# A change to a kernel

A Trainium2 kernel in raw Bass. Each change is traced through the code before it is run; then its result is given, and at the end why.

## The inputs

From the reference program:

~~~python
kernel_name = 'mk_conv_attn_hybrid_d2_conv_nchw128_r2_0a0b21'
~~~

The reference program's inputs, by name, type and shape:

~~~text
x: float32 [8, 64, 32, 32]
L0_conv_w_off1: float32 [18, 64, 3, 3]
L0_conv_b_off1: float32 [18]
L0_conv_w_dc1: float32 [64, 64, 3, 3]
L0_conv_g1: float32 [64]
L0_conv_beta1: float32 [64]
L0_conv_m1: float32 [64]
L0_conv_v1: float32 [64]
L0_conv_w_off2: float32 [18, 64, 3, 3]
L0_conv_b_off2: float32 [18]
L0_conv_w_dc2: float32 [64, 64, 3, 3]
L0_conv_g2: float32 [64]
L0_conv_beta2: float32 [64]
L0_conv_m2: float32 [64]
L0_conv_v2: float32 [64]
L1_attn_Wq: float32 [512, 64]
L1_attn_Wk: float32 [512, 64]
L1_attn_Wv: float32 [512, 64]
L1_attn_Wu: float32 [64, 512]
L1_attn_bu: float32 [64]
L1_ffn_gate_w: float32 [32, 64]
L1_ffn_gate_b: float32 [32]
L1_ffn_weight1: float32 [32, 65, 256]
L1_ffn_weight2: float32 [32, 257, 64]
~~~

## The kernel

This version passes the check below. Parts that the changes do not touch are left out, as marked.

~~~python
import concourse.bass as bass
from concourse import mybir
from contextlib import ExitStack
import numpy as np
F32 = mybir.dt.float32
F16 = mybir.dt.float16
BF16 = mybir.dt.bfloat16
I32 = mybir.dt.int32
U16 = mybir.dt.uint16
ALU = mybir.AluOpType
ACT = mybir.ActivationFunctionType
AX = mybir.AxisListType
NIMG, C, H, W = 8, 64, 32, 32
PAIRS = NIMG // 2
P = 128
PIX = H * W
TAPS = 9
NOFF = 2 * TAPS
PADR, PADC = 1, 1
HP, WP = H + 2 * PADR, W + 2 * PADC
BANK = 512
EPS_BN = 1e-5
REACHES = [2, 2]
NLOAD = 16 * 9
HALVES, HALF_ROWS = 2, H // 2
TILE_ROWS, TILE_COLS = 4, 8
TR, TC = H // TILE_ROWS, W // TILE_COLS
GUARD = 4
SLOTS, HY_SLOTS = 3, 3
IMAGES = [[0, 2, 1, 3], [5, 7, 4, 6]]
PARTS = 12
ROW_COORD, ROW_MOD, ROW_ONE, ROWS_OFF = 12, 13, 19, 20
OFF_HEAD, OFF_TAIL = 16, 160
MARGIN = 4
FIRST_BANK = 4
OUT_ROWS = 12
VERSIONS, NEAR_VERSIONS = 17, 15
COPIED_FROM, ADDED_FROM = 1, 2
def group_rows(g, axis):
    return slice(32 * (2 * g + axis), 32 * (2 * g + axis) + ROWS_OFF)
class Conv:
    pass
def coords(n):
    tile_row, tap = divmod(n, TAPS)
    return [("x", tap, tile_row), ("y", tap, tile_row)]
FIRST_WEIGHTED = [("w", ky, part, 0) for ky in range(3) for part in range(2)][0:5]
FIRST_COORDS = [("x", tap, -1) for tap in range(3)] + coords(0) + coords(1) + [("x", tap, -1) for tap in range(3, 6)]
AHEAD = 2
STEP_WEIGHTED = {0: (2, 1, 0), 4: (0, 0, 1), 5: (0, 1, 1), 6: (1, 0, 1), 7: (1, 1, 1), 8: (2, 0, 1)}
def step_items(tile_row, tap):
    items = coords(TAPS * tile_row + tap + AHEAD)
    if tap in STEP_WEIGHTED:
        ky, part, later = STEP_WEIGHTED[tap]
        items.append(("w", ky, part, tile_row + later))
    return items
BEFORE_LOOP = len(FIRST_WEIGHTED) + len(FIRST_COORDS)
PER_ROW = sum(len(step_items(0, tap)) for tap in range(TAPS))
ITEMS = FIRST_WEIGHTED + FIRST_COORDS + [
    item for tile_row in range(TR) for tap in range(TAPS) for item in step_items(tile_row, tap)]
EMPTIED_AT = {item: k + 1 for k, item in enumerate(ITEMS)}
assert PER_ROW % 2 == 0
def slot_banks(m, k):
    return m.ps[:, FIRST_BANK + 2 * (k % 2):FIRST_BANK + 2 * (k % 2) + 2, :]
def window(cv):
    return TILE_ROWS + 2 * cv.reach, TILE_COLS + 2 * cv.reach, 2 - cv.reach
def near_columns(cv, c, kx):
    _, cols, ahead = window(cv)
    at = TILE_COLS * c + ahead - 2 * kx
    first = max(at, 0)
    return first, min(at + cols, W) - first, first - at
def weighted_near(nc, m, cv, k, ky, part):
    for col in (2 * part, 2 * part + 1):
        for half in range(2):
            for g in range(2):
                image = IMAGES[g][2 * half]
                rows = slice(C * (image % 2), C * (image % 2) + C)
                last = nc.tensor.matmul(
                    m.ps[C * half:C * half + C, FIRST_BANK + 2 * (k % 2) + g, (col % 2) * 192:(col % 2) * 192 + 192],
                    m.stage[rows, col, 2 * g:2 * g + 2, :].rearrange("p a n -> p (a n)"),
                    cv.w_dc[rows, 3 * ky:3 * ky + 3, :], start=True, stop=True, skip_group_check=True)
    last.then_inc(cv.filled, 1)
def columns_near(nc, m, cv, k, tap, row, n):
    rows, cols, ahead = window(cv)
    kx = tap % 3
    for late in range(2):
        wide = 2 * cv.reach if late else TILE_COLS
        first = MARGIN + row * W + ahead - 2 * kx + TILE_COLS * late
        for g in range(2):
            part = group_rows(g, 1)
            src = m.near_off[part, tap, first:first + n * W].rearrange("p (r c w) -> p r c w", c=TC, w=TILE_COLS)
            dst = slot_banks(m, k)[:, g, 0:n * TC * cols].rearrange("p (r c w) -> p r c w", c=TC, w=cols)
            last = nc.tensor.matmul(dst[:, :, :, TILE_COLS * late:TILE_COLS * late + wide],
# ... lines 93 to 95 left out
def rows_near(nc, m, cv, k, tap):
    n = window(cv)[0]
    for g in range(2):
        part = group_rows(g, 0)
        last = nc.tensor.matmul(slot_banks(m, k)[:, g, 0:n * W], m.near_sel[part, tap // 3, :],
                                m.near_off[part, tap, MARGIN:MARGIN + n * W], start=True, stop=True,
                                skip_group_check=True)
    last.then_inc(cv.filled, 1)
def first_row(cv, tap):
    return window(cv)[2] - 2 * (tap // 3)
def s_rows(m, cv, n):
    rows, cols, _ = window(cv)
    return m.s[:, n % SLOTS, 0:rows * 2 * TC * cols].rearrange("p (r g n) -> p r g n", g=2, n=TC * cols)
def sampler_pe(nc, pe, m, cv):
    old = 2 * cv.reach
    for k, item in enumerate(FIRST_COORDS, len(FIRST_WEIGHTED)):
        kind, tap, tile_row = item
        pe.wait_ge(cv.emptied, k - 1)
        pe.wait_ge(cv.off_near, tap + 1)
        if kind == "y":
            rows_near(nc, m, cv, k, tap)
# ... lines 117 to 120 left out
    with pe.Fori(0, TR) as i:
        k = BEFORE_LOOP
        for t in range(TAPS):
            tap = (t + AHEAD) % TAPS
            pe.wait_ge(cv.emptied, i * PER_ROW + (k - 1))
            pe.wait_ge(cv.off_near, i * TAPS + (t + AHEAD + 1))
            columns_near(nc, m, cv, k, tap, old, TILE_ROWS)
            k += 1
# ... lines 129 to 136 left out
            n = window(cv)[0]
            r0 = TILE_ROWS + first_row(cv, t)
            pe.wait_ge(cv.s_ready, i * (2 * TAPS) + (2 * t + 2))
            for col in range(TC):
# ... lines 141 to 162 left out
def x_block(m, cv, tap, tile_row, first=0, n=TILE_ROWS):
    cols = TC * window(cv)[1]
    at = m.hx_near[:, tile_row % 2, tap, 0:TILE_ROWS * 2 * cols]
    return at.rearrange("p (r g n) -> p r g n", g=2, n=cols)[:, first:first + n, :, :]
def y_rows(m, cv, n):
    rows = window(cv)[0]
    return m.hy_near[:, n % HY_SLOTS, GUARD:GUARD + rows * 2 * W].rearrange("p (r g c) -> p r g c", g=2, c=W)
def weighted_act(nc, act, m, cv, k, ky, part):
    act.wait_ge(cv.filled, k + 1)
    nc.scalar.copy(m.yk[:, ky, :, 2 * part:2 * part + 2, :].rearrange("p g a n -> p g (a n)"),
                   slot_banks(m, k)[:, :, 0:384]).then_inc(cv.emptied, 1)
def columns_act(nc, act, m, cv, k, tap, tile_row):
    act.wait_ge(cv.filled, k + 1)
    n = 2 * cv.reach if tile_row < 0 else TILE_ROWS
    block = x_block(m, cv, tap, tile_row, TILE_ROWS - n, n).rearrange("p r g n -> p g r n")
    cols = TC * window(cv)[1]
    nc.scalar.activation(block, slot_banks(m, k)[:, :, 0:n * cols].rearrange("p g (r n) -> p g r n", n=cols), ACT.Abs
                         ).then_inc(cv.emptied, 1)
def rows_act(nc, act, m, cv, k, n):
    act.wait_ge(cv.filled, k + 1)
    if n >= HY_SLOTS:
        act.wait_ge(cv.s_ready, 2 * (n - HY_SLOTS) + 2)
    rows = window(cv)[0]
    nc.scalar.activation(y_rows(m, cv, n).rearrange("p r g c -> p g r c"),
                         slot_banks(m, k)[:, :, 0:rows * W].rearrange("p g (r c) -> p g r c", c=W), ACT.Abs,
                         bias=m.row_bias[:, n // TAPS:n // TAPS + 1]).then_inc(cv.emptied, 1)
def item_act(nc, act, m, cv, k):
    kind, a, b = ITEMS[k][0:3]
    if kind == "x":
        if b > 0:
            act.wait_ge(cv.s_ready, 2 * (TAPS * (b - 1) + a) + 2)
        columns_act(nc, act, m, cv, k, a, b)
    elif kind == "y":
        rows_act(nc, act, m, cv, k, TAPS * b + a)
    else:
        if ITEMS[k][3]:
            act.wait_ge(cv.sampled, TAPS * (ITEMS[k][3] - 1) + 3 * a + 3)
        weighted_act(nc, act, m, cv, k, a, b)
def out_rows(m, first, n):
    return m.ps[:, 0:PAIRS, first * W:(first + n) * W]
def sum_rows(m, first, n):
    return m.tokens[:, :, first * W:(first + n) * W]
def sampler_act(nc, act, m, cv):
    k = len(FIRST_WEIGHTED)
    for _ in FIRST_COORDS:
        item_act(nc, act, m, cv, k)
        k += 1
    for tile_row in range(TR):
        for t in range(TAPS):
            if t == 2 and tile_row >= 2:
                cv.rows_act(act, tile_row - 2)
            for kind, *_ in step_items(tile_row, t):
                if t == TAPS - 1 and kind == "w" and tile_row < TR - 1:
                    act.wait_ge(cv.sampled, TAPS * (tile_row + 1))
                    first, n = (TILE_ROWS, 2 * TILE_ROWS) if tile_row == 0 else (2 * TILE_ROWS, TILE_ROWS)
                    at = TILE_ROWS * (tile_row - 1) + first
                    nc.scalar.copy(sum_rows(m, at, n), out_rows(m, first, n)).then_inc(cv.copied, 1)
                item_act(nc, act, m, cv, k)
                k += 1
    cv.last_act(act)
def sampler_dve(nc, dve, m, cv):
    rows, cols, ahead = window(cv)
    old = 2 * cv.reach
    hat = (1.0, 1.0, ALU.min, ALU.subtract)
    def hats(n):
        tile_row, tap = divmod(n, TAPS)
        dve.wait_ge(cv.emptied, EMPTIED_AT["x", tap, tile_row])
        x = x_block(m, cv, tap, tile_row)
        nc.vector.tensor_scalar(x, x, *hat).then_inc(cv.hats, 1)
        dve.wait_ge(cv.emptied, EMPTIED_AT["y", tap, tile_row])
        y = y_rows(m, cv, n)
        nc.vector.tensor_scalar(y, y, *hat).then_inc(cv.hats, 1)
    def weights(n):
        tile_row, tap = divmod(n, TAPS)
        if n >= SLOTS:
            dve.wait_ge(cv.sampled, n - SLOTS + 1)
        dve.wait_ge(cv.hats, 5 if n == 0 else 6 + 2 * n + 2)
        for first, count, x in ((0, old, x_block(m, cv, tap, tile_row - 1, TILE_ROWS - old, old)),
                                (old, TILE_ROWS, x_block(m, cv, tap, tile_row))):
            y = m.hy_near[:, n % HY_SLOTS, GUARD + first * 2 * W + ahead - 2 * (tap % 3):]
            y = bass.AP(y.tensor, y.offset, [y.ap[0], [W, 2 * count], [TILE_COLS, TC], [1, cols]])
            dst = s_rows(m, cv, n)[:, first:first + count, :, :]
            nc.vector.tensor_tensor(dst.rearrange("p r g (a c) -> p (r g) a c", a=TC), y,
                                    x.rearrange("p r g (a c) -> p (r g) a c", a=TC), ALU.mult).then_inc(cv.s_ready, 1)
    nc.vector.tensor_copy(m.prime[:, 0:1], m.b_off[:, 0:1]).then_inc(cv.copied, COPIED_FROM)
    nc.vector.tensor_copy(m.prime[:, 1:2], m.b_off[:, 0:1]).then_inc(cv.added, ADDED_FROM)
    def first_hats(taps):
        for tap in taps:
            dve.wait_ge(cv.emptied, EMPTIED_AT["x", tap, -1])
            x = x_block(m, cv, tap, -1, TILE_ROWS - old, old)
            nc.vector.tensor_scalar(x, x, *hat).then_inc(cv.hats, 1)
    first_hats(range(3))
    hats(0)
    dve.wait_ge(cv.cleared, 1)
    for n in range(TR * TAPS):
        if n + 1 < TR * TAPS:
            hats(n + 1)
        if n == 0:
            first_hats(range(3, 6))
        if n % TAPS == 0 and n // TAPS >= 2:
            below = n // TAPS - 1
            dve.wait_ge(cv.sampled, n)
            dve.wait_ge(cv.copied, COPIED_FROM + below + 1)
            first = TILE_ROWS * (below - 1)
            nc.vector.tensor_tensor(sum_rows(m, first, 2 * TILE_ROWS), sum_rows(m, first, 2 * TILE_ROWS),
                                    out_rows(m, 0, 2 * TILE_ROWS), ALU.add).then_inc(cv.added, 1)
            cv.rows_dve(dve, below - 1)
        weights(n)
    dve.wait_ge(cv.sampled, TR * TAPS)
    dve.wait_ge(cv.copied, COPIED_FROM + TR - 1)
    first = TILE_ROWS * (TR - 2)
    for pr in range(PAIRS):
        part = m.tokens[:, pr, first * W:H * W]
        nc.vector.tensor_tensor(part, part, m.ps[:, pr, 0:2 * TILE_ROWS * W], ALU.add).then_inc(cv.added, 1)
    cv.last_dve(dve)
def sampler_pool(nc, pool, m, cv):
    rows = window(cv)[0]
    for half in range(HALVES):
        pool.wait_ge(cv.moved[half], MOVES)
    for n in range(TR * TAPS + AHEAD):
        tile_row, tap = divmod(n, TAPS)
        if tile_row:
            pool.wait_ge(cv.filled, EMPTIED_AT["y", tap, tile_row - 1])
        at = OFF_HEAD + tap * PIX + (TILE_ROWS * tile_row + first_row(cv, tap)) * W - MARGIN
        size = rows * W + 2 * MARGIN
        nc.gpsimd.tensor_copy(m.near_off[:, tap, 0:size], m.off_flat[:, at:at + size]).then_inc(cv.off_near, 1)
        if tap == AHEAD - 1 and tile_row:
            pool.wait_ge(cv.filled, EMPTIED_AT["w", 2, 1, tile_row - 1])
            stage_pool(nc, m, cv, min(tile_row, TR - 1))
def stage_pool(nc, m, cv, tile_row):
    for pr in range(PAIRS):
        src = cv.src[:, pr, :].rearrange("p (r c) -> p r c", c=WP)
        rows = src[:, PADR + TILE_ROWS * tile_row:PADR + TILE_ROWS * (tile_row + 1), PADC:PADC + W]
        nc.gpsimd.tensor_copy(m.stage[:, :, pr, :].rearrange("p a (r c) -> p a r c", c=TILE_COLS),
                              rows.rearrange("p r (a c) -> p a r c", c=TILE_COLS)).then_inc(cv.staged, 1)
ALL_SLOTS, RING = 2, 4
def weighted_all(nc, pe, m, cv, count, tile_row, part, ky):
    if count >= RING:
        pe.wait_ge(cv.all_emptied, count - RING + 2)
    for col in (2 * part, 2 * part + 1):
        for j in range(4):
            for g in range(2):
                image = IMAGES[g][j]
                rows = slice(C * (image % 2), C * (image % 2) + C)
                last = nc.tensor.matmul(
                    m.ps[32 * j:32 * j + 32, FIRST_BANK + (count + g) % RING, (col % 2) * 192:(col % 2) * 192 + 192],
                    m.tiled[rows, image // 2, tile_row, col, :], cv.w_dc[rows, 3 * ky:3 * ky + 3, :], start=True, stop=True, skip_group_check=True)
                if col % 2 and j == 3:
                    last.then_inc(cv.all_filled, 1)
def columns_all(nc, pe, m, cv, count, h, tap, col):
    pe.wait_ge(cv.all_emptied, count - RING + 2)
    for g in range(2):
        rows = group_rows(g, 1)
        nc.tensor.matmul(m.ps[:, FIRST_BANK + (count + g) % RING, :],
                         m.sel[rows, (TILE_COLS * col - 2 * (tap % 3) + 4) // 2, :],
                         m.off[rows, tap, HALF_ROWS * W * h:HALF_ROWS * W * (h + 1)],
                         start=True, stop=True, skip_group_check=True).then_inc(cv.all_filled, 1)
def rows_all(nc, pe, m, cv, count, h, tap, tile_row):
    pe.wait_ge(cv.all_emptied, count - RING + 2)
    for g in range(2):
        rows = group_rows(g, 0)
        nc.tensor.matmul(m.ps[:, FIRST_BANK + (count + g) % RING, :],
                         m.sel[rows, (TILE_ROWS * tile_row - 2 * (tap // 3) + 4) // 2, :],
                         m.off[rows, tap, HALF_ROWS * W * h:HALF_ROWS * W * (h + 1)],
                         start=True, stop=True, skip_group_check=True).then_inc(cv.all_filled, 1)
def clear_out(nc, pe, m, cv, h):
    for bank in range(PAIRS):
        if h:
            pe.wait_ge(cv.finished, bank + 1)
        nc.tensor.matmul(m.ps[:, bank, :], m.zeros[:, 0:P], m.zeros[:, :], start=True, stop=True,
                         skip_group_check=True)
def ring_bank(m, count):
    return m.ps[:, FIRST_BANK + count % RING, :]
def all_pe(nc, pe, m, cv):
    count, n = 0, 0
    pe.wait_ge(cv.tiled, TILED)
    pe.wait_ge(cv.emptied, len(FIRST_WEIGHTED))
    for half in range(HALVES):
        pe.wait_ge(cv.moved[half], MOVES)
    for h in range(HALVES):
        clear_out(nc, pe, m, cv, h)
        for tap in range(TAPS):
# ... lines 345 to 367 left out
def all_act(nc, act, m, cv):
    count, n = 0, 0
    for h in range(HALVES):
        for tap in range(TAPS):
            if tap % 3 == 0:
# ... lines 373 to 399 left out
def all_dve(nc, dve, m, cv):
    count, n, made = 0, 0, 0
    for h in range(HALVES):
        for tap in range(TAPS):
            if tap % 3 == 0:
# ... lines 405 to 435 left out
    for half in range(HALVES):
# ... lines 437 to 453 left out
def offsets_act(nc, act, m, cv):
    for bank in range(4):
        act.wait_ge(cv.off_in_psum, bank // 2 + 1)
        nc.scalar.activation(m.off32[:, bank, :], m.ps[:, bank, :], ACT.Identity,
                             bias=m.b_off[:, cv.k:cv.k + 1]).then_inc(cv.off_ready, 1)
        nc.scalar.activation(m.parts[:, bank, 0, :], m.ps[:, bank, :], ACT.Identity,
                             bias=m.b_off[:, cv.k:cv.k + 1]).then_inc(cv.off_ready, 1)
    for k in range(len(FIRST_WEIGHTED)):
        item_act(nc, act, m, cv, k)
def offsets_dve(nc, dve, m, cv):
    for bank in range(4):
# ... lines 465 to 468 left out
        if bank == 3:
            dve.wait_ge(cv.max_ready, 4)
            nc.vector.tensor_reduce(m.abs_max[:, 4:5], m.abs_max[:, 0:4], AX.X, ALU.max).then_inc(cv.max_ready, 1)
        dve.wait_ge(cv.off_ready, 2 * bank + 2)
        dve.wait_ge(cv.max_ready, bank + 1)
# ... lines 474 to 479 left out
TILED = HALVES * PAIRS * TC
def tiles_pool(nc, pool, m, cv):
    for h in range(HALVES):
        for pr in range(PAIRS):
            src = cv.src[:, pr, :].rearrange("p (r c) -> p r c", c=WP)
            for col in range(TC):
                part = src[:, PADR + HALF_ROWS * h:PADR + HALF_ROWS * (h + 1),
                           PADC + TILE_COLS * col:PADC + TILE_COLS * (col + 1)]
                nc.gpsimd.tensor_copy(m.tiled[:, pr, TR // 2 * h:TR // 2 * (h + 1), col, :].rearrange(
                    "p a (r c) -> p a r c", c=TILE_COLS), part.rearrange("p (a r) c -> p a r c", r=TILE_ROWS)
                    ).then_inc(cv.tiled, 1)
def offsets_sp(nc, sp, m, cv):
    for half in range(HALVES):
        for g in range(2):
            sp.wait_ge(cv.split, 3 * (2 * half + g + 1))
            for j in range(4):
                sp.dma_start(cv.scratch[half, g, :, j, :, :].rearrange("k t n -> t k n"),
                             m.parts[32 * j:32 * j + NOFF, 2 * half + g, :, :]).then_inc(cv.bounced[half][g], 16)
        for g in range(2):
            sp.wait_ge(cv.bounced[half][g], 64)
            for axis in range(2):
                r = 32 * (2 * g + axis)
                sp.dma_start(m.off[r:r + PARTS, :, half * BANK:(half + 1) * BANK],
                             cv.scratch[half, g, :, :, TAPS * axis:TAPS * (axis + 1), :].rearrange("k j t n -> (k j) t n")
                             ).then_inc(cv.moved[half], 16)
MOVES = 4 * 16
CONV1_LOADS = 16 * 10
HEADS, WINDOW, TQ = 8, 32, 32
HG = 2
H4 = HEADS // HG
KEYS = TQ + WINDOW
TILES = P // TQ
BLOCKS = PIX // P
EPS_LN = 1e-5
STATS = 2 * PIX // P
MASK_SCALE, MASKED = 32768.0, -65504.0
# ... lines 516 to 543 left out
    def square(pr):
        act.wait_ge(ln.centred, pr + 1)
        if pr >= 2:
            act.wait_ge(ln.squares_summed, pr - 1)
        nc.scalar.activation(ln.square[:, pr % 2, :, :], ln.xt[pr], ACT.Square).then_inc(ln.squared, 1)
# ... lines 549 to 565 left out
def norm_dve(nc, dve, m, ln):
    def over_channels(stat):
        return stat.rearrange("p (b a) -> p b a", a=2).unsqueeze(3).to_broadcast([P, PIX // P, 2, C])
    def centre(pr):
        turned = m.ps[:, 4 * (pr % 2):4 * (pr % 2) + 2, :].rearrange("p a n -> p (a n)").rearrange(
            "p (b a c) -> p b a c", a=2, c=C)
        dve.wait_ge(ln.turned, pr + 1)
        nc.vector.tensor_reduce(ln.mean[:, pr, :].rearrange("p (b a) -> p b a", a=2), turned, AX.X, ALU.add
                                ).then_inc(ln.summed, 1)
        dve.wait_ge(ln.summed, pr + 1)
        nc.vector.tensor_scalar(ln.mean[:, pr, :], ln.mean[:, pr, :], 1.0 / C, None, ALU.mult
                                ).then_inc(ln.mean_ready, 1)
        dve.wait_ge(ln.mean_ready, pr + 1)
        nc.vector.tensor_tensor(ln.xt[pr].rearrange("p b (a c) -> p b a c", a=2), turned,
                                over_channels(ln.mean[:, pr, :]), ALU.subtract).then_inc(ln.centred, 1)
    def variance(pr):
        dve.wait_ge(ln.squared, pr + 1)
        nc.vector.tensor_reduce(ln.squares[:, pr, :].rearrange("p (b a) -> p b a", a=2),
                                ln.square[:, pr % 2, :, :].rearrange("p b (a c) -> p b a c", a=2), AX.X, ALU.add
                                ).then_inc(ln.squares_summed, 1)
    def invert(pr):
        dve.wait_ge(ln.std_ready, pr + 1)
        nc.vector.reciprocal(ln.rstd[:, pr, :], ln.rstd[:, pr, :]).then_inc(ln.rstd_ready, 1)
# ... lines 589 to 595 left out
    invert(PAIRS - 1)
def norm_pool(nc, pool, m, ln):
    for pr in range(PAIRS):
        pool.wait_ge(ln.rstd_ready, pr + 1)
        x = ln.xt[pr].rearrange("p b (a c) -> p b a c", a=2)
        nc.gpsimd.tensor_tensor(x, x, ln.rstd[:, pr, :].rearrange("p (b a) -> p b a", a=2).unsqueeze(3).to_broadcast(
            [P, PIX // P, 2, C]), ALU.mult).then_inc(ln.scaled, 1)
TURN_AHEAD, SCORES_AHEAD, QUERIES_AHEAD = 1, 2, 3
ALL_BLOCKS = PAIRS * BLOCKS
def attention_pe(nc, pe, m, at):
    def queries(i, b, hg):
        if b:
            pe.wait_ge(at.g_ready, (i * BLOCKS + b - 1) * 2 + hg + 1)
        first = WINDOW + b % BLOCKS * P
        for h in range(H4):
            last = nc.tensor.matmul(m.ps[:, hg, h * P:(h + 1) * P], at.a_heads[:, hg * H4 + h, :],
                                    at.xh[:, bass.ds(i + b // BLOCKS, 1), first:first + P], start=True, stop=True)
        last.then_inc(at.g_in_psum, 1)
# ... lines 614 to 628 left out
    def turn_keys(i, b):
        if b:
            pe.wait_ge(at.xw_ready, (i * BLOCKS + b) * 2)
        pe.wait_ge(at.windows_ready, i * BLOCKS + b + 1)
        for j in range(TILES):
            last = nc.tensor.transpose(m.ps[:, 5, j * P:(j + 1) * P], at.windows[:, b % 4, j, :], m.identity[:, :])
        last.then_inc(at.xw_in_psum, 1)
    def turn_probs(i, b, image):
        if image == 0:
            pe.wait_ge(at.probs_ready, i * BLOCKS + b + 1)
        if b or image:
            pe.wait_ge(at.pt_ready, (i * BLOCKS + b) * 2 + image)
        for j in range(TILES):
            last = nc.tensor.transpose(m.ps[:, 4, j * P:(j + 1) * P], at.p[:, b % 2, image, j * P:(j + 1) * P],
                                       m.identity[:, :])
        last.then_inc(at.pt_in_psum, 1)
    def values(i, b, image):
        pe.wait_ge(at.pt_ready, (i * BLOCKS + b) * 2 + image + 1)
        if image == 0:
            pe.wait_ge(at.xw_ready, (i * BLOCKS + b) * 2 + 2)
        pe.wait_ge(at.z_ready, (i * BLOCKS + b) * 2 + image + 1)
        for j in range(TILES):
            last = nc.tensor.matmul(m.ps[:, 6, j * P:(j + 1) * P], at.xw[:, b % 2, image, j, :],
                                    at.pt[:, image, j * P:(j + 1) * P], start=True, stop=True)
        last.then_inc(at.z_in_psum, 1)
    def project_values(i, b):
        pe.wait_ge(at.z_ready, (i * BLOCKS + b) * 2 + 3)
        pe.wait_ge(at.added, i * BLOCKS + b + 1)
        z = at.z[:, :, :].rearrange("p a (j h q) -> p a h j q", j=TILES, h=H4)
        for h in range(H4):
            for image in range(2):
                last = nc.tensor.matmul(m.ps[C * image:C * image + C, 7, (b % 2) * P:(b % 2 + 1) * P],
                                        at.b_heads[:, h, :], z[:, image, h, :, :], start=(h == 0), stop=(h == H4 - 1),
                                        skip_group_check=True)
        last.then_inc(at.projected, 1)
# ... lines 664 to 690 left out
    def queries(i, b, hg):
        if b >= 2:
            act.wait_ge(at.scores_in_psum, i * BLOCKS + b - 1)
        act.wait_ge(at.g_in_psum, (i * BLOCKS + b) * 2 + hg + 1)
        nc.scalar.copy(at.g[:, b % 2, hg, :, :].rearrange("p j (h q) -> p h j q", h=H4),
                       m.ps[:, hg, :].rearrange("p (h j q) -> p h j q", h=H4, j=TILES)).then_inc(at.g_ready, 1)
    def exponentials(i, b):
        act.wait_ge(at.shifted, i * BLOCKS + b + 1)
        nc.scalar.activation(at.p[:, b % 2, :, :], at.p[:, b % 2, :, :], ACT.Exp).then_inc(at.exp_ready, 1)
    def probs(i, b, image):
        if b:
            act.wait_ge(at.z_in_psum, (i * BLOCKS + b - 1) * 2 + image + 1)
        act.wait_ge(at.pt_in_psum, (i * BLOCKS + b) * 2 + image + 1)
        nc.scalar.copy(at.pt[:, image, :], m.ps[:, 4, :]).then_inc(at.pt_ready, 1)
    def values(i, b, image):
        if image == 0:
            act.wait_ge(at.projected, i * BLOCKS + b + 1)
        act.wait_ge(at.z_in_psum, (i * BLOCKS + b) * 2 + image + 1)
        nc.scalar.copy(at.z[:, image, :], m.ps[:, 6, :]).then_inc(at.z_ready, 1)
# ... lines 710 to 728 left out
def attention_dve(nc, dve, m, at):
    bank = m.ps[:, 2:4, :].rearrange("p a n -> p (a n)").rearrange("p (g a k) -> p a g k", a=2, k=KEYS)
    def block(b):
        return at.p[:, b % 2, :, :].rearrange("p a (g k) -> p a g k", k=KEYS)
    def less_max(i, b):
        st = at.stats[:, b % 2, :, :, :]
        dve.wait_ge(at.scores_in_psum, i * BLOCKS + b + 1)
        if b >= 2:
            dve.wait_ge(at.pt_in_psum, (i * BLOCKS + b - 1) * 2)
        nc.vector.tensor_reduce(st[:, 0, :, :], bank, AX.X, ALU.max).then_inc(at.max_ready, 1)
        dve.wait_ge(at.max_ready, i * BLOCKS + b + 1)
        nc.vector.tensor_tensor(block(b), bank, st[:, 0, :, :].unsqueeze(3).to_broadcast([P, 2, TILES * HG, KEYS]),
                                ALU.subtract).then_inc(at.shifted, 1)
    def sums(i, b):
        st = at.stats[:, b % 2, :, :, :]
        dve.wait_ge(at.exp_ready, i * BLOCKS + b + 1)
        nc.vector.tensor_reduce(st[:, 1, :, :], block(b), AX.X, ALU.add).then_inc(at.sum_ready, 1)
        dve.wait_ge(at.sum_ready, i * BLOCKS + b + 1)
        nc.vector.reciprocal(st[:, 2, :, :], st[:, 1, :, :]).then_inc(at.rsum_ready, 1)
    def keys(i, b):
        dve.wait_ge(at.xw_in_psum, i * BLOCKS + b + 1)
        if b:
            dve.wait_ge(at.projected, i * BLOCKS + b)
        for hg in range(HG):
            rows = slice(KEYS * hg, KEYS * hg + KEYS)
            nc.vector.tensor_copy(at.xw[rows, b % 2, :, :, hg * C:(hg + 1) * C].rearrange("p a j c -> p j a c"),
                                  m.ps[rows, 5, :].rearrange("p (j a c) -> p j a c", j=TILES, a=2)
                                  ).then_inc(at.xw_ready, 1)
    def join(i, b):
        dve.wait_ge(at.projected, i * BLOCKS + b + 2)
        tok = m.tokens[:, bass.ds(i, 1), b * P:(b + 1) * P].rearrange("p a n -> p (a n)")
        nc.vector.scalar_tensor_tensor(tok, m.ps[:, 7, (b % 2) * P:(b % 2 + 1) * P], m.bu[:, 0:1], tok,
                                       ALU.add, ALU.add).then_inc(at.added, 1)
# ... lines 762 to 769 left out
    with dve.Fori(0, PAIRS) as i:
        for b in range(BLOCKS):
# ... lines 772 to 774 left out
            join(i, b)
def attention_pool(nc, pool, m, at):
    def windows(b):
        if b >= 4:
            pool.wait_ge(at.xw_in_psum, b - 3)
        if b % BLOCKS == 0 and b < ALL_BLOCKS:
            pool.wait_ge(at.ln.normed, b // BLOCKS + 1)
        first = at.xh[:, b // BLOCKS, b % BLOCKS * P:b % BLOCKS * P + KEYS]
        nc.gpsimd.tensor_copy(at.windows[:, b % 4, :, :].rearrange("p j (a k) -> p j a k", a=2),
                              bass.AP(first.tensor, first.offset, [first.ap[0], [TQ, TILES], [0, 2], [1, KEYS]])
                              ).then_inc(at.windows_ready, 1)
        if b >= 2:
            pool.wait_ge(at.scores_in_psum, b - 1)
        nc.gpsimd.tensor_tensor(at.pair_windows[:, b % 2, :, :, :],
                                bass.AP(first.tensor, first.offset, [first.ap[0], [TQ, TILES], [0, 2], [1, KEYS]]),
                                m.image_of[:, :].unsqueeze(1).unsqueeze(3).to_broadcast([P, TILES, 2, KEYS]),
                                ALU.mult).then_inc(at.pair_windows_ready, 1)
    def probs(b):
        p = at.p[:, b % 2, :, :].rearrange("p a (g k) -> p (a g) k", k=KEYS)
        pool.wait_ge(at.rsum_ready, b + 1)
        scale = at.stats[:, b % 2, 2, :, :].rearrange("p a g -> p (a g)")
        nc.gpsimd.tensor_tensor(p, p, scale.unsqueeze(2).to_broadcast([P, 2 * TILES * HG, KEYS]),
                                ALU.mult).then_inc(at.probs_ready, 1)
# ... lines 798 to 803 left out
EXPERTS, TOPK, HID = 32, 8, 256
GROUPS = NIMG * EXPERTS // P
PER_GROUP = NIMG // GROUPS
CHUNKS = PIX // P
MH = HID // P
HIDDEN_TURNED = [2, 3, 6, 7]
POOLED, POOLED_TURNED, ANSWER, ANSWERS = 2, 3, 0, 3
HIDDEN_BANKS, ANSWER_TURNED = [0, 1, 4, 5], [4, 5]
SIDE, ROWS = 4, 32
def experts_pe(nc, pe, m, ex):
    def logits(group):
        pe.wait_ge(ex.ln.normed, 2 * group + 2)
        pe.wait_ge(ex.ln.centred, 3 + group)
        for half in range(2):
            for pr in (2 * group, 2 * group + 1):
                last = nc.tensor.matmul(m.ps[2 * EXPERTS * (pr % 2):2 * EXPERTS * (pr % 2 + 1), 4 * group + half, :],
                                        m.w_gate[:, :], ex.ln.xh[pr][:, half * BANK:(half + 1) * BANK],
                                        start=True, stop=True)
        last.then_inc(ex.logits_in_psum, 1)
# ... lines 823 to 882 left out
    for pr in range(PAIRS):
        if pr >= 2:
            pe.wait_ge(ex.joined, 2 * (pr - 1))
        for half in range(2):
            for image in range(2):
                b = 2 * pr + image
                rows = slice(EXPERTS * (b % PER_GROUP), EXPERTS * (b % PER_GROUP + 1))
                last = nc.tensor.matmul(m.ps[C * image:C * image + C, 4 + 2 * (pr % 2) + half, :],
                                        ex.answers[rows, b // PER_GROUP, :],
                                        ex.pick[rows, b // PER_GROUP, half * BANK:(half + 1) * BANK],
                                        start=True, stop=True, skip_group_check=True)
            last.then_inc(ex.spread, 1)
def experts_act(nc, act, m, ex):
    def logits(g):
        act.wait_ge(ex.logits_in_psum, g + 1)
        for half in range(2):
            nc.scalar.activation(ex.pick[:, g, half * BANK:(half + 1) * BANK], m.ps[:, 4 * g + half, :],
                                 ACT.Identity, bias=m.b_gate[:, 0:1]).then_inc(ex.logits_ready, 1)
    def exponentials(g):
        act.wait_ge(ex.gate_max, g + 1)
        nc.scalar.activation(ex.pick[:, g, :], ex.pick[:, g, :], ACT.Exp, bias=ex.neg_max[:, g:g + 1],
                             accum_out=ex.gate_sum[:, g:g + 1]).then_inc(ex.gate_exp, 1)
# ... lines 905 to 920 left out
def experts_dve(nc, dve, m, ex):
    norm_dve(nc, dve, m, ex.ln)
    for g in range(GROUPS):
        dve.wait_ge(ex.logits_ready, 2 * g + 2)
        nc.vector.max(ex.top[:, g, 0, :], ex.pick[:, g, :]).then_inc(ex.top_steps, 1)
        dve.wait_ge(ex.top_steps, g + 1)
        nc.vector.tensor_scalar(ex.neg_max[:, g:g + 1], ex.top[:, g, 0, 0:1], -1.0, None, ALU.mult
                                ).then_inc(ex.gate_max, 1)
        dve.wait_ge(ex.gate_exp, g + 1)
        nc.vector.max(ex.top[:, g, 1, :], ex.pick[:, g, :]).then_inc(ex.pick_steps, 1)
        nc.vector.reciprocal(ex.gate_rsum[:, g:g + 1], ex.gate_sum[:, g:g + 1]).then_inc(ex.rsum_ready, 1)
        dve.wait_ge(ex.pick_steps, 3 * g + 1)
# ... lines 933 to 959 left out
    for pr in range(PAIRS):
        for half in range(2):
            cols = slice(half * BANK, (half + 1) * BANK)
            dve.wait_ge(ex.spread, 2 * pr + half + 1)
            nc.vector.tensor_tensor(m.tokens[:, pr, cols], m.tokens[:, pr, cols],
                                    m.ps[:, 4 + 2 * (pr % 2) + half, :], ALU.add).then_inc(ex.joined, 1)
class Memory:
    pass
def program(nc, a, out):
    ctx = ExitStack()
    with ctx:
        def sb(name, shape, dt=F32):
            return ctx.enter_context(nc.sbuf_tensor(name, shape, dt))
        def sem(name):
            return ctx.enter_context(nc.semaphore(name))
        m = Memory()
        m.ps = ctx.enter_context(nc.psum_tensor("banks", [P, 8, BANK], F32))
# ... lines 977 to 980 left out
        m.zeros = sb("zeros", [P, BANK], F16)
        hy_buffer = sb("hy", [P, 2 * 2 * (PIX + 2 * GUARD)])
        m.hy = hy_buffer[:, :].rearrange("p (s g n) -> p s g n", s=2, g=2)
        hy_room = BANK + 2 * GUARD
# ... lines 985 to 988 left out
        m.yk = y_buffer[:, 0:4608].rearrange("p (k g c n) -> p k g c n", k=3, g=2, c=TC)
        m.hx_near = y_buffer[:, 4608:4608 + 2 * TAPS * 384].rearrange("p (s t n) -> p s t n", s=2, t=TAPS)
        m.stage = sb("stage", [P, TC, PAIRS, TILE_ROWS * TILE_COLS])
        m.near_off = sb("near_off", [P, TAPS, 3 * MARGIN + 8 * W], BF16)
        s_buffer = sb("s", [P, 3072])
        m.s = s_buffer[:, 0:SLOTS * 768].rearrange("p (s n) -> p s n", s=SLOTS)
        m.s_all = s_buffer[:, 0:ALL_SLOTS * 2 * BANK].rearrange("p (s g n) -> p s g n", s=ALL_SLOTS, g=2)
        m.tokens = sb("tokens", [P, PAIRS, PIX])
        bn = sb("bn", [P, 2, 4])
        bn_inv = sb("bn_inv", [P, 2])
        bn_shift = sb("bn_shift", [P, 2])
        bn_tmp = sb("bn_tmp", [P, 4])
        m.abs_max = sb("abs_max", [P, PAIRS + 1])
        m.off32 = hy_buffer[:, 0:4 * BANK].rearrange("p (b n) -> p b n", b=4)
        m.parts = m.tokens[:, 0:3, :].rearrange("p a n -> p (a n)").bitcast(BF16).rearrange(
            "p (b k n) -> p b k n", b=4, k=3)
        far = sb("far", [1, 6])
        far_flag = sb("far_flag", [1, 2], I32)
        m.b_off = sb("b_off", [P, 2])
        m.row_bias = sb("row_bias", [P, TR + 1])
        m.prime = sb("prime", [P, 2])
        eps_bn = sb("eps_bn", [P, 1])
        loaded = sem("loaded")
        prepared = sem("prepared")
        bn_sqrt = sem("bn_sqrt")
        bn_steps = sem("bn_steps")
        bn_ready = sem("bn_ready")
        off_cleared = sem("off_cleared")
        convs, places = [], []
        off_buffer = sb("off", [P, OFF_HEAD + TAPS * PIX + OFF_TAIL], BF16)
        m.off_flat = off_buffer[:, :]
        m.off = off_buffer[:, OFF_HEAD:OFF_HEAD + TAPS * PIX].rearrange("p (t n) -> p t n", t=TAPS)
        m.convs = convs
        m.x_loaded = [sem(f"x_loaded{i}") for i in range(PAIRS)]
        m.conv1_loaded, w_off_loaded = sem("conv1_loaded"), sem("w_off_loaded")
        for k in range(2):
            cv = Conv()
            cv.k = k
            cv.reach = REACHES[k]
            cv.w_dc_loaded = [(m.conv1_loaded, CONV1_LOADS), (loaded, NLOAD)][k]
            spare = k * ((PAIRS + 1) * (WINDOW + PIX) - PAIRS * HP * WP)
            place = sb(f"src{k}", [P, PAIRS * HP * WP + spare])
            places.append(place)
            cv.src = place[:, 0:PAIRS * HP * WP].rearrange("p (i n) -> p i n", i=PAIRS)
            cv.w_off = sb(f"w_off{k}", [P, TAPS, NOFF])
            cv.w_dc = sb(f"w_dc{k}", [P, TAPS, C])
            cv.off_in_psum = sem(f"c{k}_off_in_psum")
            cv.max_ready = sem(f"c{k}_max_ready")
            cv.max_turned = sem(f"c{k}_max_turned")
            cv.max_steps = sem(f"c{k}_max_steps")
            cv.flag_ready = sem(f"c{k}_flag_ready")
            cv.off_ready = sem(f"c{k}_off_ready")
            cv.split = sem(f"c{k}_split")
            cv.bounced = [[sem(f"c{k}_bounced{h}{g}") for g in range(2)] for h in range(HALVES)]
            cv.moved = [sem(f"c{k}_moved{h}") for h in range(HALVES)]
            cv.scratch = nc.dram_tensor(f"offsets{k}_dram", (HALVES, 2, 3, 4, NOFF, BANK), BF16, kind="Internal").ap()
            cv.tiled = sem(f"c{k}_tiled")
            cv.staged = sem(f"c{k}_staged")
            cv.off_near = sem(f"c{k}_off_near")
            cv.cleared = sem(f"c{k}_cleared")
            cv.filled = sem(f"c{k}_filled")
# ... lines 1050 to 1060 left out
        def finish0_act(act, h, strips_done):
            act.wait_ge(convs[0].sampled, strips_done)
            for pr in range(PAIRS):
                dst = convs[1].src[:, pr, :].rearrange("p (r c) -> p r c", c=WP)
                nc.scalar.activation(dst[:, PADR + HALF_ROWS * h:PADR + HALF_ROWS * (h + 1), PADC:PADC + W],
                                     m.ps[:, pr, :].rearrange("p (r c) -> p r c", c=W), ACT.Relu,
                                     bias=bn_shift[:, 0:1], scale=bn_inv[:, 0:1]
                                     ).then_inc([convs[0].finished, convs[0].done][h], 1)
        def finish0_dve(dve, h, strips_done):
            pass
        def finish1_dve(dve, h, strips_done):
            dve.wait_ge(convs[1].sampled, strips_done)
            for pr in range(PAIRS):
                src = convs[0].src[:, pr, :].rearrange("p (r c) -> p r c", c=WP)
                nc.vector.scalar_tensor_tensor(
                    m.tokens[:, pr, BANK * h:BANK * (h + 1)].rearrange("p (r c) -> p r c", c=W),
                    m.ps[:, pr, :].rearrange("p (r c) -> p r c", c=W), bn_inv[:, 1:2],
                    src[:, PADR + HALF_ROWS * h:PADR + HALF_ROWS * (h + 1), PADC:PADC + W],
                    ALU.mult, ALU.add).then_inc([convs[1].finished, convs[1].done][h], 1)
        def finish1_act(act, h, strips_done):
            for pr in range(PAIRS):
                act.wait_ge([convs[1].finished, convs[1].done][h], pr + 1)
                tok = m.tokens[:, pr, BANK * h:BANK * (h + 1)]
                nc.scalar.activation(tok, tok, ACT.Relu, bias=bn_shift[:, 1:2]
                                     ).then_inc([convs[1].copied, at.ln.tokens_ready][h], 1)
        def image_rows(buffer, first, n):
            rows = buffer[:, :, :].rearrange("p i (r c) -> p i r c", c=WP)
            return rows[:, :, PADR + first:PADR + first + n, PADC:PADC + W]
        def summed(first, n):
            return m.tokens[:, :, first * W:(first + n) * W].rearrange("p i (r c) -> p i r c", c=W)
        def rows0_act(act, tile_row):
            act.wait_ge(convs[0].added, ADDED_FROM + tile_row + 1)
            first = TILE_ROWS * tile_row
            nc.scalar.activation(image_rows(convs[1].src, first, TILE_ROWS), summed(first, TILE_ROWS), ACT.Relu,
                                 bias=bn_shift[:, 0:1], scale=bn_inv[:, 0:1])
        def last0_act(act):
            first = TILE_ROWS * (TR - 2)
            for pr in range(PAIRS):
                act.wait_ge(convs[0].added, ADDED_FROM + TR - 2 + pr + 1)
                nc.scalar.activation(image_rows(convs[1].src, first, 2 * TILE_ROWS)[:, pr, :, :],
                                     summed(first, 2 * TILE_ROWS)[:, pr, :, :], ACT.Relu,
                                     bias=bn_shift[:, 0:1], scale=bn_inv[:, 0:1]).then_inc(convs[0].done, 1)
        def rows1_dve(dve, tile_row):
            dve.wait_ge(convs[1].added, ADDED_FROM + tile_row + 1)
            first = TILE_ROWS * tile_row
            for pr in range(PAIRS):
                part = summed(first, TILE_ROWS)[:, pr, :, :]
                nc.vector.scalar_tensor_tensor(part, part, bn_inv[:, 1:2],
                                               image_rows(convs[0].src, first, TILE_ROWS)[:, pr, :, :],
                                               ALU.mult, ALU.add).then_inc(convs[1].finished, 1)
        def rows1_act(act, tile_row):
            act.wait_ge(convs[1].finished, PAIRS * (tile_row + 1))
            tok = summed(TILE_ROWS * tile_row, TILE_ROWS)
            nc.scalar.activation(tok, tok, ACT.Relu, bias=bn_shift[:, 1:2])
        def last1_dve(dve):
            first = TILE_ROWS * (TR - 2)
            for pr in range(PAIRS):
                dve.wait_ge(convs[1].added, ADDED_FROM + TR - 2 + pr + 1)
                part = summed(first, 2 * TILE_ROWS)[:, pr, :, :]
                nc.vector.scalar_tensor_tensor(part, part, bn_inv[:, 1:2],
                                               image_rows(convs[0].src, first, 2 * TILE_ROWS)[:, pr, :, :],
                                               ALU.mult, ALU.add).then_inc(convs[1].done, 1)
        def last1_act(act):
            first = TILE_ROWS * (TR - 2)
            for pr in range(PAIRS):
                act.wait_ge(convs[1].done, pr + 1)
                tok = summed(first, 2 * TILE_ROWS)[:, pr, :, :]
                nc.scalar.activation(tok, tok, ACT.Relu, bias=bn_shift[:, 1:2]).then_inc(at.ln.tokens_ready, 1)
# ... lines 1129 to 1134 left out
        at = Attention()
# ... lines 1136 to 1140 left out
        at.xh = src1[:, :].rearrange("p (i n) -> p i n", i=PAIRS + 1)
        at.windows = src0[:, 0:2048].rearrange("p (s j n) -> p s j n", s=4, j=TILES)
        at.pair_windows = src0[:, 2048:3072].rearrange("p (s j a k) -> p s j a k", s=2, j=TILES, a=2)
        at.g = hx_all[:, 0:2048].rearrange("p (s g j n) -> p s g j n", s=2, g=HG, j=TILES)
        at.p = hx_all[:, 2048:4096].rearrange("p (s a n) -> p s a n", s=2, a=2)
        at.pt = hx_all[:, 4096:5120].rearrange("p (a n) -> p a n", a=2)
        at.xw = hat_all[:, 0:2048].rearrange("p (s a j n) -> p s a j n", s=2, a=2, j=TILES)
        at.z = hat_all[:, 2048:3072].rearrange("p (a n) -> p a n", a=2)
        at.a_heads = s_all[:, 0:1024].rearrange("p (h n) -> p h n", h=HEADS)
        at.b_heads = y_all[:, 8192:8448].rearrange("p (h n) -> p h n", h=H4)
        at.stats = sb("stats", [P, 2, 3, 2, TILES * HG])
        at.mark = sb("mark", [P, 3])
        at.ln, ex = LayerNorm(), Experts()
        ex.ln = LayerNorm()
        at.ln.xh = [at.xh[:, pr, WINDOW:WINDOW + PIX] for pr in range(PAIRS)]
        at.ln.xt = [hx_all[:, 2048 + pr * PIX:2048 + (pr + 1) * PIX].rearrange("p (b n) -> p b n", n=P)
                    for pr in range(PAIRS)]
# ... lines 1158 to 1178 left out
        at.g_in_psum = sem("at_g_in_psum")
        at.g_ready = sem("at_g_ready")
        at.xw_in_psum = sem("at_xw_in_psum")
        at.xw_ready = sem("at_xw_ready")
        at.scores_in_psum = sem("at_scores_in_psum")
        at.shifted = sem("at_shifted")
        at.probs_ready = sem("at_probs_ready")
        at.pt_in_psum = sem("at_pt_in_psum")
        at.pt_ready = sem("at_pt_ready")
        at.z_in_psum = sem("at_z_in_psum")
        at.z_ready = sem("at_z_ready")
        at.projected = sem("at_projected")
        at.added = sem("at_added")
        at.windows_ready = sem("at_windows_ready")
        at.pair_windows_ready = sem("at_pair_windows_ready")
        at.exp_ready = sem("at_exp_ready")
        at.max_ready = sem("at_max_ready")
        at.sum_ready = sem("at_sum_ready")
        at.rsum_ready = sem("at_rsum_ready")
# ... lines 1198 to 1257 left out
        for rg in range(4):
            conv1_loads.append((m.sel[32 * rg:32 * rg + ROWS_OFF, :, :], a["sel"][rg]))
            conv1_loads.append((off_buffer.bitcast(U16)[32 * rg + ROW_COORD:32 * rg + ROW_ONE + 1, OFF_HEAD:OFF_HEAD + TAPS * PIX], a["places"][rg]))
        loads = [(m.identity[:, :], a["identity"]),
                 (convs[1].w_off[:, :, :], a["w_off2"]), (convs[1].w_dc[:, :, :], a["w_dc2"]),
# ... lines 1263 to 1267 left out
        def _(sp):
# ... lines 1269 to 1274 left out
            for i in range(2, PAIRS):
                sp.dma_start(convs[0].src[:, i, :], a["x"][:, i, :]).then_inc(m.x_loaded[i], 16)
            sp.wait_ge(off_cleared, 1)
            for dst, src in conv1_loads:
                sp.dma_start(dst, src).then_inc(m.conv1_loaded, 16)
# ... lines 1280 to 1282 left out
                offsets_sp(nc, sp, m, cv)
            sp.wait_ge(convs[1].done, PAIRS)
            sp.wait_ge(at.ln.tokens_ready, PAIRS)
            sp.dma_start(w_attn, a["w_attn"]).then_inc(heads_loaded, 16)
            sp.wait_ge(heads_in_psum, 2)
            sp.dma_start(ex.w1[0:C + 1, :, :], a["w1"]).then_inc(ex.w_loaded, 16)
            for k in range(MH):
                sp.dma_start(ex.w2[k], a["w2"][:, k, :, :]).then_inc(ex.w_loaded, 16)
            sp.dma_start(ex.w2_bias, a["w2_bias"]).then_inc(ex.w_loaded, 16)
            for i in range(PAIRS):
                sp.wait_ge(ex.joined, 2 * i + 2)
                sp.dma_start(out[i], m.tokens[:, i, :]).then_inc(out_done, 16)
            sp.wait_ge(out_done, 16 * PAIRS)
        @block.gpsimd
        def _(pool):
            nc.gpsimd.memset(eps_bn[:, :], EPS_BN).then_inc(prepared, 1)
            nc.gpsimd.memset(m.zeros[:, :], 0.0).then_inc(prepared, 1)
            nc.gpsimd.memset(m.eps_ln[:, :], EPS_LN).then_inc(prepared, 1)
            nc.gpsimd.memset(hy_buffer[:, :], 0.0).then_inc(prepared, 1)
            nc.gpsimd.memset(places[1][:, :], 0.0).then_inc(prepared, 1)
            for cv in convs:
                if cv.k == 0:
                    for pr in range(PAIRS):
                        pool.wait_ge(m.x_loaded[pr], 16)
                else:
                    pool.wait_ge(convs[0].done, PAIRS)
                nc.gpsimd.memset(m.hx_near[:, 1, 6:TAPS, :], 0.0).then_inc(cv.cleared, 1)
                stage_pool(nc, m, cv, 0)
                pool.wait_ge(cv.flag_ready, 1)
                flag = nc.gpsimd.value_load(far_flag[0:1, cv.k:cv.k + 1], min_val=0, max_val=1)
                with pool.If(flag == 0):
                    sampler_pool(nc, pool, m, cv)
                with pool.Else():
                    tiles_pool(nc, pool, m, cv)
            pool.wait_ge(convs[1].done, PAIRS)
            nc.gpsimd.memset(hat_all[:, 0:2048], 0.0).then_inc(cleared, 1)
            for i in range(PAIRS):
                nc.gpsimd.memset(at.xh[:, i, 0:WINDOW], 0.0).then_inc(cleared, 1)
            nc.gpsimd.memset(at.xh[:, PAIRS, :], 0.0).then_inc(cleared, 1)
            pool.wait_ge(cleared, 2 + PAIRS)
            norm_pool(nc, pool, m, at.ln)
            attention_pool(nc, pool, m, at)
            pool.wait_ge(at.added, 2 + ALL_BLOCKS)
            norm_pool(nc, pool, m, ex.ln)
            pool.wait_ge(ex.ln.scaled, PAIRS)
            nc.gpsimd.memset(ex.pooled[0:C, :, :], 0.0).then_inc(ex.pooled_set, 1)
            nc.gpsimd.memset(ex.pooled[C:C + 1, :, :], 1.0).then_inc(ex.pooled_set, 1)
        @block.scalar
        def _(act):
            act.wait_ge(w_off_loaded, 64)
            act.wait_ge(prepared, 1)
            for k in range(2):
                nc.scalar.activation(bn_tmp[:, k:k + 1], bn[:, k, 3:4], ACT.Sqrt, bias=eps_bn[:, 0:1]
                                     ).then_inc(bn_sqrt, 1)
            act.wait_ge(prepared, 5)
# ... lines 1338 to 1346 left out
            def head_products():
                act.wait_ge(heads_cleared, 1)
                act.wait_ge(heads_in_psum, 2)
                for image in range(2):
                    rows = slice(C * image, C * image + C)
                    nc.scalar.activation(at.a_heads[rows, :, rows],
                                         m.ps[rows, 6, :].rearrange("p (h n) -> p h n", h=HEADS),
                                         ACT.Copy, scale=1.0 / 8.0).then_inc(heads_ready, 1)
                nc.scalar.copy(at.b_heads[:, :, :], m.ps[:, 7, 0:H4 * C].rearrange("p (h n) -> p h n", h=H4)
                               ).then_inc(heads_ready, 1)
# ... lines 1357 to 1360 left out
        def _(dve):
            nc.vector.memset(off_buffer[:, :], 0.0).then_inc(off_cleared, 1)
            dve.wait_ge(bn_sqrt, 2)
            nc.vector.reciprocal(bn_tmp[:, 2:4], bn_tmp[:, 0:2]).then_inc(bn_steps, 1)
# ... lines 1365 to 1371 left out
            for cv in convs:
                offsets_dve(nc, dve, m, cv)
                dve.wait_ge(cv.max_turned, 1)
                nc.vector.tensor_reduce(far[0:1, cv.k:cv.k + 1], m.ps[0:1, 0, 0:P], AX.X, ALU.max
                                        ).then_inc(cv.max_steps, 1)
                dve.wait_ge(cv.max_steps, 1)
# ... lines 1378 to 1394 left out
        def _(pe):
# ... lines 1396 to 1400 left out
            for cv in convs:
# ... lines 1402 to 1405 left out
                nc.tensor.transpose(m.ps[0:1, 0, 0:P], m.abs_max[:, 4:5], m.identity[:, :]).then_inc(cv.max_turned, 1)
                pe.wait_ge(cv.moved[0], MOVES)
                pe.wait_ge(cv.flag_ready, 1)
                flag = nc.tensor.value_load(far_flag[0:1, cv.k:cv.k + 1], min_val=0, max_val=1)
# ... lines 1410 to 1433 left out
def constants():
# ... lines 1435 to 1438 left out
    for axis in range(2):
        at = [pixel // TILE_COLS, pixel % TILE_COLS][axis]
        for version in range(VERSIONS):
            for row in range(PARTS):
                sel[axis::2, row, version] = np.arange(P) // 32 == row % 4
            sel[axis::2, ROW_COORD, version] = 1
            sel[axis::2, ROW_ONE, version] = -2 - (2 * version - 4) - at
# ... lines 1446 to 1465 left out
    c["row_bias"] = np.tile(-TILE_ROWS * np.arange(TR + 1, dtype=f32), (P, 1))
# ... lines 1467 to 1470 left out
    c["mask"] = np.tile(np.where((kk > qq) & (kk <= qq + WINDOW), 0.0, MASKED), (1, TILES * HG)).astype(f16)
    return c
def layout(v):
# ... lines 1474 to 1485 left out
    d["bn"] = np.stack([np.stack([np.tile(v[f"L0_conv_{n}{k}"], 2) for n in ("g", "beta", "m", "v")], 1)
# ... lines 1487 to 1490 left out
    d["bu"] = np.tile(v["L1_attn_bu"], 2)[:, None]
# ... lines 1492 to 1496 left out
    d["b_gate"] = np.tile(v["L1_ffn_gate_b"], PER_GROUP)[:, None]
# ... lines 1498 to 1500 left out
    d["w2_bias"] = np.tile(w2[:, HID], (PER_GROUP, 1))
    return d
def kernel(**inputs):
# ... lines 1504 to 1510 left out
    for name, x in {**layout(given), **constants()}.items():
        x = _np.ascontiguousarray(x)
        arrays[f"in_{name}_dram"] = x
        aps[name] = nc.dram_tensor(f"in_{name}_dram", x.shape, _mybir.dt.from_np(x.dtype), kind="ExternalInput").ap()
    out = nc.dram_tensor("out_dram", (PAIRS, P, PIX), F32, kind="ExternalOutput").ap()
# ... lines 1516 to 1519 left out
~~~

## The check

Each version is built for the chip and then run in the instruction-level simulator with its race detector on. The run must end, and the outputs must be finite and agree with the reference within bounds. A version can fail by a data race, a semaphore race, a deadlock, NaN or inf, wrong values, a read of memory that it has not written, or a refusal by the build. The simulator fills memory that was never written with NaN and refuses most reads of bytes that still belong to an earlier tile.

## Change 1, to the kernel above

~~~diff
--- before.py
+++ after.py
@@ -277,15 +277,21 @@
     cv.last_dve(dve)
 def sampler_pool(nc, pool, m, cv):
     rows = window(cv)[0]
-    for half in range(HALVES):
-        pool.wait_ge(cv.moved[half], MOVES)
+    moved = 0
     for n in range(TR * TAPS + AHEAD):
         tile_row, tap = divmod(n, TAPS)
         if tile_row:
             pool.wait_ge(cv.filled, EMPTIED_AT["y", tap, tile_row - 1])
-        at = OFF_HEAD + tap * PIX + (TILE_ROWS * tile_row + first_row(cv, tap)) * W - MARGIN
+        row = TILE_ROWS * tile_row + first_row(cv, tap)
+        first = row * W - MARGIN
+        left_out = max(-first, 0)
+        if moved == 0 or moved == 1 and row + rows >= HALF_ROWS:
+            pool.wait_ge(cv.moved[moved], MOVES)
+            moved += 1
+        at = OFF_HEAD + tap * PIX + first
         size = rows * W + 2 * MARGIN
-        nc.gpsimd.tensor_copy(m.near_off[:, tap, 0:size], m.off_flat[:, at:at + size]).then_inc(cv.off_near, 1)
+        nc.gpsimd.tensor_copy(m.near_off[:, tap, left_out:size], m.off_flat[:, at + left_out:at + size]
+                              ).then_inc(cv.off_near, 1)
         if tap == AHEAD - 1 and tile_row:
             pool.wait_ge(cv.filled, EMPTIED_AT["w", 2, 1, tile_row - 1])
             stage_pool(nc, m, cv, min(tile_row, TR - 1))
@@ -1013,7 +1019,7 @@
         bn_sqrt = sem("bn_sqrt")
         bn_steps = sem("bn_steps")
         bn_ready = sem("bn_ready")
-        off_cleared = sem("off_cleared")
+        off_cleared, near_cleared = sem("off_cleared"), sem("near_cleared")
         convs, places = [], []
         off_buffer = sb("off", [P, OFF_HEAD + TAPS * PIX + OFF_TAIL], BF16)
         m.off_flat = off_buffer[:, :]
@@ -1307,6 +1313,9 @@
                 else:
                     pool.wait_ge(convs[0].done, PAIRS)
                 nc.gpsimd.memset(m.hx_near[:, 1, 6:TAPS, :], 0.0).then_inc(cv.cleared, 1)
+                if cv.k == 0:
+                    nc.gpsimd.memset(m.near_off[:, :, :], 0.0).then_inc(near_cleared, 1)
+                    pool.wait_ge(near_cleared, 1)
                 stage_pool(nc, m, cv, 0)
                 pool.wait_ge(cv.flag_ready, 1)
                 flag = nc.gpsimd.value_load(far_flag[0:1, cv.k:cv.k + 1], min_val=0, max_val=1)
~~~

### Trace

1. The diff, hunk by hunk.
- `sampler_pool`: two waits on `cv.moved[0]` and `cv.moved[1]` before the loop become one wait at the first trip and one at the first window with `row + rows >= HALF_ROWS`. The copy into `m.near_off` skips `left_out` leading elements.
- `program`: a new semaphore `near_cleared`.
- Pool block: for conv 0, a memset of all of `m.near_off` and a wait on it.

2. Sizes. Both reaches are 2, so `window` gives rows 8, cols 12, ahead 0. `first_row` is 0 for taps 0-2, -2 for taps 3-5 and -4 for taps 6-8. `size` is 8*32 + 8 = 264, and `near_off` holds 12 + 256 = 268 elements per tap.

3. First trips of the copy. n=0: row 0, first -4, left_out 4. It reads `off_flat[16:276]`, pixels 0 to 259 of tap 0. n=3: row -2, first -68, left_out 68, so the source begins at pixel 0 of tap 3 and ends at pixel 195. n=6: row -4, first -132, left_out 132, ending at pixel 131. Source and destination lengths are equal (260, 196, 132). Nothing touches the previous tap's tail, which belongs to half 1.

4. Does any trip before the second wait read half 1? In tile_row 1 the largest end is tap 0: row 4, end row 12, pixel 388, below 512. Tap 6 there has row 0, left_out 4. At n=18, tile_row 2 tap 0, row is 8 and 8+8 = 16, so the condition holds before the copy reads up to pixel 516. `and` binds before `or`, so the test reads as meant, and `moved` reaches 2, after which neither arm holds and index 2 is never used. The last trip, n=73 (tile_row 8, tap 1), takes no new wait. For `m.off` itself the split wait is exact.

5. Are the skipped elements initialised? `near_off` is memset on Pool in conv 0, with `pool.wait_ge(near_cleared, 1)` before any copy. That is the semaphore wait the Trainium skill (GPSIMD engine) asks for between dependent Pool instructions. PE reads come after `off_near`. In conv 1 the skipped elements keep finite copies from conv 0. The new memset's earlier readers: none in conv 0.

6. Can zeros there change an output? Rows above the image now have zero coordinates, and `min(|0|,1) - 1` is -1, a real weight where a far coordinate gave 0. The first ones sit at window rows with `r0 = TILE_ROWS + first_row`, i.e. band rows 2-3 for taps 3-5 and 0-3 for taps 6-8. `sampler_act` at tile_row 0 copies with `first, n = (4, 8)`, dropping band rows 0 to 3. The four margin elements before pixel 0 fall in columns outside the image, which `near_columns` clips. The matmul lines that use it are partly left out, but the printed indices put these values outside what is kept.

7. What else did the removed early wait on `moved[1]` order? In `offsets_sp`, `moved[1]` follows `sp.wait_ge(cv.bounced[1][g], 64)`, so it also certified that the bounce DMAs had finished reading `m.parts[..., 2*half + g, ...]` for half 1. `m.parts` is not a buffer of its own: `m.parts = m.tokens[:, 0:3, :]...bitcast(BF16)` with b=4, k=3. Each bank takes 1536 bf16 = 768 fp32 words. Bank 2 is words 1536-2303 and bank 3 is words 2304-3071 of `tokens`.

8. First writer of `tokens` in the near path. `sampler_act`, tile_row 0, t=8: `act.wait_ge(cv.sampled, TAPS * (tile_row + 1))`, value 9, then `nc.scalar.copy(sum_rows(m, at, n), ...)` with at = 4*(-1)+4 = 0, n = 8. That writes `tokens[:, pr, 0:256]` for each pr. For pr=2 it is words 2048-2303, inside bank 2, exactly its k=2 part. The half 1, g=0 bounce DMAs read that on partitions 32j to 32j+17. The two accesses share bytes.

9. Does anything order them now? `sampled` 9 needs the samples of n = 0..8. These need `s_ready` 18, whose hats need items up to n=8. PE runs AHEAD 2, so it waits for `off_near` up to t + 3 = 11 at t=8. `off_near` 11 is n=10, in tile_row 1. The wait on `moved[1]` comes at n=18. So the chain to `sampled` 9 passes `moved[0]`, `flag_ready` and the sampler's own semaphores, but not `moved[1]`.

10. Could `moved[0]` imply the half 1 bounces? SP issues the half 0 moves, then waits `split` 9, issues the half 1 g=0 bounces, `split` 12, the g=1 bounces, then waits `bounced[1]`. `moved[0]` reaches 64 from half 0 moves alone. The half 1 bounces are issued after them and their completion is unseen. The Trainium skill (DMA page) says transfers through the same engines are not ordered and only the full completion increment shows that data moved. `flag_ready` is raised by DVE and says nothing about the reads by DMA.

11. Another path? `sampler_dve`, `sampler_act` and the ACT callbacks are printed and do not name `moved` or `bounced`. The PE block prints `pe.wait_ge(cv.moved[0], MOVES)` only; lines 1410 to 1433 and parts of `sampler_pe` are left out, as are some lines of the DVE and ACT blocks, so a wait on `moved[1]` there cannot be excluded. No printed access there would need one, since the near path reads `near_off`, and `all_pe` carries its own waits.

12. Remaining places. `hy` shares bytes with `off32`, read by DVE for the split; `flag_ready` is raised later on DVE's queue, though the deciding lines are left out. No count deadlocks: SP needs nothing from the sampler to finish half 1, so the wait at n=18 is met.

13. Weighing. The copy bounds, memset and values hold. The exposed place is the ACT write of `tokens[:, 2, 0:256]` against the half 1 bounce reads of `m.parts`, which lost the wait that ordered them. The forecast is a data race, with the left-out lines as the main doubt.

Verdict before the run: it fails with a data race (chance of passing: 30 in 100).

### Result

The version failed with a data race.

~~~text
RaceCondition: Single-core race (core 0)
WRITE(tokens) without proper synchronization with prior op READ(tokens) that updates c0_bounced10 to 16, but this WRITE only waited on c0_bounced10 >= 0. The prior op is SDMA packets on HWDGE queue of SP (qSPDynamicHW) engines 0,1,2,3,4,5,6,7,8 (#39 on engine 0).
Prior Instruction I-97 :  SP DMACopy wait:S[c0_split]>=9 out=[dt.bfloat16@offsets0_dram_set+221184:[[512, 18], [36864, 3], [1, 512]]] in=[dt.bfloat16@tokens_set+3072:[[8192, 18], [512, 3], [1, 512]]] queue=qSPDynamicHW mode=Copy oob_is_err=True cce_op=AluOpType.bypass single_packet=False ant_dge_precooked=True  update:S[c0_bounced10]+=16
Current Instruction I-990 : ACT TensorCopy wait:S[c0_sampled]>=9 out=[dt.float32@tokens_set:[[4096, 128], [1024, 4], [1, 256]]] in=[dt.float32@banks_set+128:[[4096, 128], [512, 4], [1, 256]]]  update:S[c0_copied]++1
~~~

## Trying a fix

Steps 7 to 10 found this. The message's READ is the j=0 bounce counted by `c0_bounced10` (half 1, g=0). Its `wait:S[c0_split]>=9` belongs to SP; I-990, the `sampled` 9 copy, belongs to ACT. Waiting there on full `moved[1]` covers both g bounces and keeps Pool's late wait.

~~~diff
--- before.py
+++ after.py
@@ -214,4 +214,6 @@
             for kind, *_ in step_items(tile_row, t):
                 if t == TAPS - 1 and kind == "w" and tile_row < TR - 1:
+                    if tile_row == 0:
+                        act.wait_ge(cv.moved[1], MOVES)
                     act.wait_ge(cv.sampled, TAPS * (tile_row + 1))
                     first, n = (TILE_ROWS, 2 * TILE_ROWS) if tile_row == 0 else (2 * TILE_ROWS, TILE_ROWS)
~~~

`moved[1]` reaches 64 only after SP has seen both half 1 bounce counts at 64, so every later ACT write to `tokens` is ordered, in both convolutions. SP needs nothing from this sampler for half 1, so no cycle appears. The earlier `hy` writes ran before I-990 without a report. Left-out lines and numerical values not yet compared are the remaining risks, and they look small. Chance of passing: 88 in 100.

The patched version passed the check.

The run confirms that the patched version is clean in the simulator; it was not run on a chip. The patch cures the fault and keeps Pool's late wait and the clipped copies. It asks slightly more than the fault needs: `moved[1]` also counts the four half 1 moves into `m.off`, which this copy does not touch. It also comes after the g=1 bounces, which read bank 3; of half 1's two banks this copy writes only in bank 2's words, and the next copy, at tile_row 1, is the first to write in bank 3's.

## Why change 1 failed

The deciding rule is in the DMA page of the Trainium skill: only the full completion increment tells that a DMA is done. Before the change, `pool.wait_ge(cv.moved[1], MOVES)` stood ahead of the first `off_near`, so every sample was ordered behind the bounce reads. A chip is exposed too: a late bounce would carry sums instead of offsets to the scratch. How often that would happen is not run.

The trace in hindsight. Steps 7 to 10 decided it and hold; the wait at n=18 comes eight trips after n=10, the last one that `sampled` 9 needs. Step 11 left open a wait hidden in unprinted lines; the message settles that none orders this pair. Step 6 rested partly on left-out matmul and constant lines; the patched version keeps the zeroed margins, so its result supports that step in the simulator. Step 5 put the rule for Pool too widely: the GPSIMD page asks for that wait where an instruction reads partitions that a different core wrote, and here the memset and the copies write the same partitions with the same cores.

To carry over. When a wait is moved later because its own data is not needed yet, list what else it ordered, above all DMA reads of a buffer that shares bytes with one written afterwards, and see that a completion wait, its own or an earlier one that it follows, still orders each such write.
